# A change to a kernel

A Trainium2 kernel in raw Bass. Each change is traced through the code before it is run; then its result is given, and at the end why.

## The inputs

The reference program's inputs, by name, type and shape:

~~~text
L0_attn_x: float32 [8, 512, 128]
L0_attn_Wq: float32 [128, 128]
L0_attn_Wk: float32 [128, 128]
L0_attn_Wv: float32 [128, 128]
L0_attn_Wo: float32 [128, 128]
L0_attn_bo: float32 [128]
L0_ffn_Wr: float32 [128, 32]
L0_ffn_br: float32 [32]
L0_ffn_Wg_s: float32 [128, 64]
L0_ffn_bg_s: float32 [64]
L0_ffn_Wu_s: float32 [128, 64]
L0_ffn_bu_s: float32 [64]
L0_ffn_Wd_s: float32 [64, 128]
L0_ffn_bd_s: float32 [128]
L0_ffn_Wg: float32 [32, 128, 64]
L0_ffn_bg: float32 [32, 64]
L0_ffn_Wu: float32 [32, 128, 64]
L0_ffn_bu: float32 [32, 64]
L0_ffn_Wd: float32 [32, 64, 128]
L0_ffn_bd: float32 [32, 128]
L1_attn_w_qkv: float32 [128, 384]
L1_attn_w_out: float32 [128, 128]
L1_attn_b_out: float32 [128]
L1_attn_gamma: float32 [128]
L1_attn_beta: float32 [128]
L1_ffn_W1: float32 [8, 128, 512]
L1_ffn_b1: float32 [8, 512]
L1_ffn_W2: float32 [8, 512, 128]
L1_ffn_b2: float32 [8, 128]
L1_ffn_Wr: float32 [128, 8]
L1_ffn_br: float32 [8]
~~~

## The kernel

This version passes the check below. Parts that the changes do not touch are left out, as marked.

~~~python
from contextlib import ExitStack
import itertools
import numpy as np
import concourse.bass as bass
from concourse import mybir
ALU = mybir.AluOpType
ACT = mybir.ActivationFunctionType
AX_X = mybir.AxisListType.X
F32 = mybir.dt.float32
F32R = mybir.dt.float32r
BF16 = mybir.dt.bfloat16
U32 = mybir.dt.uint32
P = 128
D = 128
NB, S = 8, 512
NT = S // P
H, HD = 16, 8
E0, K0, I0 = 32, 8, 64
NP = E0 // 2
NPS = NP + 1
E1, I1 = 8, 512
HC = I1 // P
NJ = E1 * HC
# ... lines 24 to 26 left out
NPART = 3
GQ = D // HD
QK_ROWS = 6 * HD
GATE0, UP0, DOWN0, WR0 = 0, NPS, 2 * NPS, 3 * NPS
# ... lines 31 to 34 left out
BG, BU, BDS, BR0, B1, B2, BR1 = 0, NPS, 2 * NPS, 2 * NPS + 1, 2 * NPS + 2, 2 * NPS + 2 + NJ, 2 * NPS + 2 + NJ + E1
NBIAS = BR1 + 1
C_ID, C_NEG, C_NEGT, C_SEL0, C_SEL1 = 0, P, 2 * P, 3 * P, 3 * P + NP * P
NCONST = C_SEL1 + E1 * P
C_OSEL = NCONST
NCONST_ALL = C_OSEL + 4 * (HD + 1)
# ... lines 41 to 46 stand in the diff
LOAD1 = NW1 * P // (NW1_LOADS * NB)
VC = HD + 1
QUAD = 4
NQ = H // QUAD
NBLK = S // 32
ONE = 1
ROUND = 16
DOWNS = ("down0", "down1", "down2")
TAIL = {
# ... lines 56 to 66 left out
    ("ffn1", "attn1"): ((0, "pe", "pv_last"), (0, "dve", "half"), (0, "dve", "fin"), (3, "act", "aT_hi"),
                        (3, "dve", "aT_lo"), (5, "pe", "proj"), (7, "dve", "y_norm"), (8, "pool", "y_rstd"), (10, "dve", "y_scale"), (11, "pool", "y_add")),
}
# ... lines 70 to 82 stand in the diff
    "attn0": (None, 4, 4, 5, 6, 6, 7, 8, 8),
    "ffn1": (14, 17, 17, 18, 19, 19, 20, 21, 21),
# ... lines 85 to 91 stand in the diff
NS1 = NQ * NT
# ... lines 93 to 111 left out
class Steps:
    def __init__(self, sem, per):
        self.sem, self.per = sem, per
    def begin(self, visit):
        self.base, self.k = visit * self.per, 0
    def mark(self, ins):
        ins.then_inc(self.sem, 1)
        self.k += 1
        return self.base + self.k
    def end(self):
        assert self.k == self.per, (self.k, self.per)
# ... lines 123 to 126 left out
        def sb(name, shape, dt, stack=part):
            return alloc(name, shape, dt, stack)
# ... lines 129 to 136 left out
        self.attn = sb(which + "_attn", [P, NBLK, PC], F32)
# ... lines 138 to 148 left out
def build(nc, x_in, w0, w1, wa, biases, bd3, rows, consts, out, scratch, mixed):
    nc.disable_value_cache = True
    ctx = ExitStack()
    with ctx:
        def sb(name, shape, dt, stack=ctx):
            return stack.enter_context(nc.sbuf_tensor(name, shape, dt))
        def sem(name):
            return ctx.enter_context(nc.semaphore(name))
        x = sb("x", [P, NB * NT, D], F32)
        wa_hi, wa_lo = sb("wa_hi", [P, 2, 4, P], F32R), sb("wa_lo", [P, 2, 4, P], F32R)
        bias = sb("bias", [P, NBIAS], F32)
# ... lines 160 to 167 stand in the diff
        stats, mv = sb("stats", [P, NT, 6], F32), sb("mv", [P, NT, 2], F32)
        ve, rstd = sb("ve", [P, NT], F32), sb("rstd", [P, NT], F32)
        y_stats, y_mv = sb("y_stats", [P, NT, 6], F32), sb("y_mv", [P, NT, 2], F32)
# ... lines 171 to 177 stand in the diff
        m8 = sb("m8", [P, NT, 8], F32)
        i8 = sb("i8", [P, NT, 8], U32)
# ... lines 180 to 186 stand in the diff
        w0_hi, w0_lo = sb("w0_hi", [P, NW0, P], F32R), sb("w0_lo", [P, NW0, P], F32R)
        aT_mix = mixed_sb
        with ExitStack() as part:
            mem0 = AttnMemory("attn0", sb, part)
# ... lines 191 to 205 stand in the diff
        with ExitStack() as part:
            probs = sb("probs", [P, PRING, QUAD, S], F32, part)
# ... lines 208 to 214 stand in the diff
        w_in = [sem(f"w_in{i}") for i in range(4)]
        w_hi_done, w_lo_done = sem("w_hi_done"), sem("w_lo_done")
        w1_in, w1_hi_done, w1_lo_done = sem("w1_in"), sem("w1_hi_done"), sem("w1_lo_done")
        const_ready, pool_init = sem("const_ready"), sem("pool_init")
        ln_steps = Steps(sem("ln_steps"), 13)
# ... lines 220 to 237 stand in the diff
        init0, init1 = Steps(sem("init0_steps"), 3), Steps(sem("init1_steps"), 3)
        s_ready, k_zeroed, mx_zeroed = sem("s_ready"), sem("k_zeroed"), sem("mx_zeroed")
        s_used, neg_max = sem("s_used"), Steps(sem("neg_max_steps"), 2)
        q_ps, q_full = sem("q_ps"), sem("q_full")
        st_ready, p0_full, p0_masked, pv0_done = map(sem, ("st_ready", "p0_full", "p0_masked", "pv0_done"))
        s1_ps, p1_ready, pv1_done = sem("s1_ps"), [sem(f"p1_ready{j}") for j in range(QUAD)], sem("pv1_done")
        o_turned, eps_added, rden_ready, attn_ready = map(sem, ("o_turned", "eps_added", "rden_ready", "attn_ready"))
# ... lines 245 to 249 left out
        loads = []
        for src, hi, lo, n in ((w0, w0_hi, w0_lo, NW0 * P), (wa, wa_hi, wa_lo, 8 * P)):
            hif = hi.rearrange("p a b -> p (a b)") if len(hi.shape) == 3 else hi.rearrange("p a b c -> p (a b c)")
            lof = lo.rearrange("p a b -> p (a b)") if len(lo.shape) == 3 else lo.rearrange("p a b c -> p (a b c)")
# ... lines 254 to 261 stand in the diff
            def __init__(self, s, c):
                self.s, self.c, self.kind = s, c, STAGES[s]
                fixed = isinstance(c, int)
                self.first, self.last = fixed and c == 0, fixed and c == NB - 1
                self.very_first = self.first and s == 0
                self.causal = self.kind == "attn0"
                self.layer = 0 if self.causal else 1
                self.mem = {"attn0": mem0, "attn1": mem1}.get(self.kind)
                self.next_kind = STAGES[s + 1] if s + 1 < len(STAGES) else ""
                self.g_positive = not (self.first and STAGES[:s].count(self.kind) == 0)
            def stages_before(self, kind):
                return sum(a[:len(kind)] == kind for a in STAGES[:self.s])
            @property
            def G(self):
                return self.s * NB + self.c
            @property
            def g(self):
                return self.stages_before(self.kind) * NB + self.c
            @property
            def gf(self):
                return self.stages_before("ffn") * NB + (self.c if self.kind[:3] == "ffn" else 0)
            @property
            def ga(self):
                return self.stages_before("attn") * NB + self.c
            @property
            def parity(self):
                return self.c % 2
            @property
            def half(self):
                return 0 if self.kind[:4] == "attn" else self.parity
            def before(self):
                if self.first:
                    return Chunk(self.s - 1, NB - 1) if self.s else None
                return Chunk(self.s, self.c - 1)
            def after(self):
                if self.last:
                    return Chunk(self.s + 1, 0) if self.s + 1 < len(STAGES) else None
                return Chunk(self.s, self.c + 1)
        def settle(eng):
            if eng.engine not in passed:
                passed[eng.engine] = sem(f"passed{len(passed)}")
            eng.sem_inc(passed[eng.engine], 1)
        def products(eng, o, w_hi_, w_lo_, v_hi, v_lo, start=True, stop=True, **kw):
            eng.matmul(o, w_hi_, v_hi, start=start, stop=False, **kw)
            eng.matmul(o, w_hi_, v_lo, start=False, stop=False, **kw)
            return eng.matmul(o, w_lo_, v_hi, start=False, stop=stop, **kw)
        def reader(i, ring, n):
            if i >= ring:
                return i - ring + 1
            return max(r for r in range(n) if r % ring == i) + 1 - n
        def slot_steps(table, who, slot):
            return [step for at, engine, step in table if engine == who and at == slot]
        def prep_table(body_kind, kind, behind=""):
# ... lines 315 to 321 left out
        def run(eng, who, prep, tail_, main, between=None):
# ... lines 323 to 347 left out
        def xs_of(ch):
# ... lines 349 to 358 stand in the diff
            return 32 * (ch.ga + 1) + 48 * (ch.g + 1 if ch.causal else NB)
# ... lines 360 to 378 left out
        def pe_prep(eng, step, ch):
            w_hi_, w_lo_, blk, ne = (w0_hi, w0_lo, WR0, E0) if ch.kind == "ffn0" else (w1_hi, w1_lo, WR1, E1)
            if step == "turn":
                eng.wait_ge(ln_steps.sem, ch.G * 13 + 13)
                after_attn = ch.first and ch.s and STAGES[ch.s - 1][:4] == "attn"
                if ch.kind[:4] == "attn" and not ch.first or after_attn:
                    eng.wait_ge(v_ready, ch.stages_before("attn") * NB if after_attn else ch.ga)
                    if ch.kind == "attn0" and ch.before().first:
                        eng.wait_ge(x_done, ONE + ch.G - 1)
# ... lines 388 to 394 stand in the diff
            if step == "logits":
                eng.wait_ge(xnT_lo_ready, ch.G + 1)
                if ch.s == FIRST1 and ch.first:
                    eng.wait_ge(w1_lo_done, ONE + 1)
                products(eng, bank7[:, :], w_hi_[:, blk, :], w_lo_[:, blk, :],
                         xnT_hi[:, ch.half, :], xnT_lo[:, ch.half, :]).then_inc(lgT_ps, 1)
            if step == "lg":
                eng.wait_ge(lgT_ready, ch.gf + 1)
                settle(eng)
                for t in range(NT):
                    ins = eng.transpose(bank7[:, t * ne:(t + 1) * ne], lgT[0:ne, t * P:(t + 1) * P], ident[0:ne, 0:ne])
                ins.then_inc(lg_ps, 1)
            if step == "wT":
# ... lines 408 to 414 stand in the diff
            if step in ("k", "v"):
                eng.wait_ge(lo_cut, 2 * ch.ga + "qkv".index(step))
# ... lines 417 to 420 left out
            if step == "v":
                for t in range(NT):
                    ts = slice(t * P, (t + 1) * P)
                    ins = products(eng, bank7[:, ts], xnT_hi[:, ch.half, ts], xnT_lo[:, ch.half, ts],
                                   wa_hi[:, ch.layer, 2, :], wa_lo[:, ch.layer, 2, :])
                ins.then_inc(proj_ps, 1)
        def down0(eng, ch, p):
            eng.wait_ge(hi_ready, ch.g * NPS + p + 1)
# ... lines 429 to 440 stand in the diff
                eng.wait_ge(lo1p_ready, ROUND + ch.g * (NJ // 2) + j // 2 + 1)
# ... lines 442 to 447 left out
            ybank = bank[5 if e % 2 == 0 else 3]
# ... lines 449 to 478 left out
        def pe_tail(eng, step, ch):
# ... lines 480 to 485 left out
            if step == "y_tok":
                if ch.kind == "ffn0":
                    eng.wait_ge(yT_ready, ch.g + 1)
                else:
                    eng.wait_ge(acc_ready, ROUND + ch.g * E1 + E1)
# ... lines 491 to 502 stand in the diff
            if step == "pv_2":
                pv0(eng, ch, NQ - 1, 2)
            if step == "proj":
# ... lines 506 to 513 left out
                for t in range(NT):
                    ts = slice(t * P, (t + 1) * P)
                    ins = products(eng, tail_bank(ch)[:, ts], mem.aT_hi[:, ts], mem.aT_lo[:, ts],
                                   wa_hi[:, ch.layer, WO, :], wa_lo[:, ch.layer, WO, :])
# ... lines 518 to 544 stand in the diff
                        ins = eng.matmul(bank6[:, e:e + 1], w[:, DOWN1 + k, :].bitcast(F32), bias[:, B1 + k:B1 + k + 1],
                                         start=(i == 0), stop=(i == HC - 1))
                ins.then_inc(b2_ps, 1)
                eng.wait_ge(silu_ready, ROUND + ch.gf * NPS)
                eng.wait_ge(prod_ready, ROUND + ch.gf * NPS)
                eng.wait_ge(hid_ready, ROUND + ch.gf * NPS)
            behind = reader(j, 3, NJ) - 1
# ... lines 552 to 564 stand in the diff
            which = Q_FILLS[fill][0]
            return range(QUAD) if which is None else (2 * which, 2 * which + 1)
# ... lines 567 to 649 left out
        def act_prep(eng, step, ch):
            ne, br = (E0, BR0) if ch.kind == "ffn0" else (E1, BR1)
            if step == "hi":
                eng.wait_ge(xnT_ps, ONE + ch.G + 1)
# ... lines 654 to 659 stand in the diff
                src = bank7[:, 0:NT * ne].rearrange("p (t e) -> p t e", e=ne)
                eng.activation(aff[:, :, 0:ne], src, ACT.Sigmoid if ch.kind == "ffn0" else ACT.Copy).then_inc(aff_ready, 1)
            if step == "exp" and ch.kind == "ffn1":
                eng.wait_ge(mx_ready, ch.g + 1)
# ... lines 664 to 670 stand in the diff
                eng.activation(ch.mem.parts[:, i, 0, :], bank7[:, :], ACT.Copy, scale=SCALE if i == 0 else 1.0).then_inc(hi_cut, 1)
            if step == "v_out":
                eng.wait_ge(proj_ps, 3 * ch.ga + 3)
                eng.wait_ge(v_put, NQ * ch.ga)
                eng.activation(ch.mem.v_tok[:, :, :, :, :].rearrange("p t q h d -> p (t q h d)"), bank7[:, :], ACT.Copy).then_inc(v_ready, 1)
# ... lines 676 to 682 stand in the diff
                    eng.wait_ge(mix_in, 16 * (ch.g + 1))
                    eng.wait_ge(attn_ready, 2 * ch.ga + (2 if ch.last else 3))
                else:
                    eng.wait_ge(aT_ready, ch.ga + 1)
                eng.activation(mem.aT_hi[:, :], (mixed_sb if ch.causal else mem.aT)[:, :], ACT.Copy).then_inc(aT_hi_ready, 1)
        def act_ffn0(eng, ch, p):
# ... lines 689 to 698 stand in the diff
                i = W1_AT.index(p)
                eng.wait_ge(w1_in, 16 * (NW1_LOADS * ch.c + i + 1))
                eng.activation(w1_hif[:, bass.ds((NW1_LOADS * ch.c + i) * LOAD1, LOAD1)], stage_w1[:, :], ACT.Copy).then_inc(w1_hi_done, 1)
            if p == NPS - 1:
                hi_part(p)
        def act_ffn1(eng, ch, j):
# ... lines 705 to 715 stand in the diff
                eng.wait_ge(lo1p_ready, ROUND + ch.g * half + reader(i, NHID, half))
                eng.activation(hid[:, i % NHID, :], bank[j % 3][:, :], ACT.Relu, bias=bias[:, B1 + j:B1 + j + 1]).then_inc(hid1_ready, 1)
                if j == 0 and ch.s == FIRST1 and ch.first:
                    eng.wait_ge(h_used, ROUND + ch.gf * NPS)
# ... lines 720 to 790 left out
        def route0(eng, ch, part):
# ... lines 792 to 809 left out
            if part == "d":
                v = st.mark(eng.tensor_tensor(sel[:, :, :], sel[:, :, :], aff[:, :, :], ALU.not_equal))
                eng.wait_ge(st.sem, v)
# ... lines 813 to 830 stand in the diff
            st = top1
            r, w, bc = sel[:, :, 0:E1], wgt[:, :, 0:E1], over_experts
# ... lines 833 to 858 left out
            if part == "d":
                eng.wait_ge(e_ready, ch.g + 1)
                v = st.mark(eng.tensor_reduce(den[:, 0, :], w, AX_X, ALU.add))
                eng.wait_ge(st.sem, v)
# ... lines 863 to 883 stand in the diff
                eng.sem_inc(acc_ready, 1)
# ... lines 885 to 907 stand in the diff
        def dve_ffn1(eng, ch, j):
# ... lines 909 to 1007 left out
        def dve_tail(eng, step, ch):
            if step == "combine":
                combine(eng, ch, E1 - 1)
# ... lines 1011 to 1017 stand in the diff
            if step == "fin":
# ... lines 1019 to 1100 left out
        def mask(eng, ch, n):
# ... lines 1102 to 1108 left out
            eng.affine_select(tile, tile, pattern=[[0, 2 if fill < 2 else 4], [1, P]], compare_op=ALU.is_ge, fill=0.0,
                              base=0, channel_multiplier=-1).then_inc(p0_masked, 1)
        def pool_main(eng, ch, slot):
            if ch.kind == "ffn0":
# ... lines 1113 to 1115 left out
                if ch.s == FIRST1 - 1 and p in W1_AT:
                    i = W1_AT.index(p)
                    cols = bass.ds((NW1_LOADS * ch.c + i) * LOAD1, LOAD1)
# ... lines 1119 to 1125 stand in the diff
                if j % 2 == 0:
# ... lines 1127 to 1157 left out
        def heads_out(eng, ch):
            eng.wait_ge(aT_ready, ch.ga + 1)
            settle(eng)
            heads = mixed[bass.ds(ch.ga, 1), :, :].rearrange("g (a j d) s -> g j a d s", j=QUAD, d=HD)[0]
            for j in range(QUAD):
                eng.dma_start(heads[j], ch.mem.aT[PC * j:PC * (j + 1), :]).then_inc(perm_out, 16)
        def heads_back(eng, ch):
            eng.wait_ge(perm_out, 64 * (ch.ga + 1))
            settle(eng)
            eng.wait_ge(aT_lo_ready, ch.ga)
# ... lines 1168 to 1184 stand in the diff
                    read_stacks(eng, after, 0)
                if before.kind == "attn0":
# ... lines 1187 to 1191 left out
                if not ch.last:
                    for g in range(2, NQ):
                        read_stacks(eng, after, g)
            elif after is not None and after.kind[:4] == "attn":
# ... lines 1196 to 1209 stand in the diff
            for n, (src, _, _, cols) in enumerate(loads):
                if n >= 4:
                    eng.wait_ge(w_lo_done, n - 3)
                if n < len(loads) - 1:
                    eng.dma_start(stage_w[:, n % 4, 0:cols], src).then_inc(w_in[n % 4], 16)
                else:
                    eng.dma_start(stage_w[:, n % 4, 0:cols - P], src[:, 0:cols - P]).then_inc(w_in[n % 4], 16)
# ... lines 1217 to 1222 stand in the diff
                    dma_body(eng, s, c)
                dma_body(eng, s, NB - 1)
# ... lines 1225 to 1230 left out
        def _(eng):
            for counts in (lo_ready, lo1p_ready):
                eng.sem_inc(counts, ROUND)
# ... lines 1234 to 1252 stand in the diff
                elif ch.kind == "ffn1":
# ... lines 1254 to 1260 left out
        def _(eng):
            for counts in (x_done, w1_lo_done):
                eng.sem_inc(counts, ONE)
# ... lines 1264 to 1279 stand in the diff
            for n, (_, hi, lo, cols) in enumerate(loads):
                eng.wait_ge(w_hi_done, n + 1)
# ... lines 1282 to 1287 stand in the diff
                    st = init1
                    st.begin(0)
# ... lines 1290 to 1315 left out
        def _(eng):
            for counts in (xnT_ps,):
                eng.sem_inc(counts, ONE)
# ... lines 1319 to 1325 stand in the diff
                elif ch.kind == "ffn1":
# ... lines 1327 to 1340 left out
    w1 = np.concatenate([
        pad(f["L1_ffn_Wr"], P), cols(f["L1_ffn_W1"]), f["L1_ffn_W2"].reshape(NJ, P, D).transpose(1, 0, 2).reshape(P, -1)], 1)
# ... lines 1343 to 1348 left out
    bd3 = np.tile(f["L0_ffn_bd"], (NPART, 1))
    rows = np.tile(np.stack([f["L0_attn_bo"], f["L1_attn_b_out"], f["L1_attn_gamma"], f["L1_attn_beta"]])[None], (P, 1, 1))
    r = np.arange(P)
    consts = np.zeros((P, NCONST_ALL), np.float32)
# ... lines 1353 to 1358 left out
    for part in range(NPART):
# ... lines 1360 to 1376 left out
    scratch = nc.dram_tensor("parts_dram", (2 * NB, 2, H, QK_ROWS, S), BF16, kind="Internal").ap()
# ... lines 1378 to 1382 left out
~~~

## The check

Each version is built for the chip and then run in the instruction-level simulator with its race detector on. The run must end, and the outputs must be finite and agree with the reference within bounds. A version can fail by a data race, a semaphore race, a deadlock, NaN or inf, wrong values, a read of memory that it has not written, or a refusal by the build. The simulator fills memory that was never written with NaN and refuses most reads of bytes that still belong to an earlier tile.

## Change 1, to the kernel above

~~~diff
--- before.py
+++ after.py
@@ -41,6 +41,8 @@
 STAGES = ("ffn0", "attn0", "ffn0", "ffn1", "attn1", "ffn1")
 FIRST1 = 3
 LAG = 3
+NWB = 4
+NGATE = 3
 NH0, NH1 = 5, 4
 NHID = 3
 NW1_LOADS = 4
@@ -70,13 +72,13 @@
 QKV_STEPS = (("pool", "keep"), ("pe", "q"), ("act", "q_hi"), ("dve", "q_lo"), ("pe", "k"), ("act", "k_hi"), ("dve", "k_lo"), ("pe", "v"), ("act", "v_out"))
 NORM_STEPS = (("dve", "ln_a"), ("dve", "ln_b"), ("pool", "rstd"), ("dve", "xn_a"), ("dve", "xn_b"), ("pe", "turn"), ("act", "hi"), ("dve", "lo"))
 ROUTE_STEPS = (("pe", "logits"), ("act", "lgT"), ("pe", "lg"), ("act", "aff"), ("dve", "top_a"), ("dve", "top_b"), ("dve", "top_c"),
-               ("act", "exp"), ("dve", "top_d"), ("dve", "top_e"), ("pe", "wT"), ("act", "wT_out"))
+               ("act", "exp"), ("dve", "top_d"), ("pe", "wT"), ("act", "wT_out"))
 PREP = {
-    "ffn0": ((0, 1, 2, 3, 4, 6, 6, 7), (8, 8, 9, 9, 10, 11, 12, 12, 13, 14, 16, 16)),
-    "ffn0 after attn0": ((6, 6, 7, 9, 9, 10, 10, 10), (11, 11, 12, 12, 13, 13, 13, 14, 15, 15, 16, 16)),
-    "attn0": ((0, 0, 0, 1, 1, 2, 2, 3), (5, 5, 6, 6, 7, 7, 7, 8, 9, 9, 11, 11)),
-    "ffn1": ((4, 5, 6, 8, 9, 12, 12, 14), (16, 16, 18, 18, 19, 20, 21, 23, 24, 25, 28, 28)),
-    "attn1": ((0, 0, 1, 2, 2, 3, 3, 3), (8, 8, 9, 9, 10, 10, 10, 11, 12, 12, 13, 13)),
+    "ffn0": ((0, 0, 1, 2, 3, 4, 4, 5), (6, 6, 7, 7, 8, 9, 10, 10, 11, 12, 12)),
+    "ffn0 after attn0": ((4, 4, 5, 8, 8, 10, 10, 11), (12, 12, 13, 13, 13, 13, 14, 14, 14, 15, 15)),
+    "attn0": ((0, 0, 0, 1, 1, 2, 2, 3), (5, 5, 6, 6, 7, 7, 7, 8, 9, 11, 11)),
+    "ffn1": ((4, 5, 6, 8, 9, 12, 12, 14), (16, 16, 18, 18, 19, 20, 21, 23, 24, 26, 26)),
+    "attn1": ((0, 0, 1, 2, 2, 3, 3, 3), (8, 8, 9, 9, 10, 10, 10, 11, 12, 13, 13)),
 }
 QKV_AT = {
     "ffn0": (None, 11, 11, 11, 12, 12, 12, 13, 14),
@@ -85,7 +87,9 @@
     "attn1": (11, 4, 4, 4, 5, 5, 5, 7, 7),
 }
 FIRST_PUT = {"ffn0": 16, "ffn1": 25}
-W1_AT = (10, 12, 14, 16)
+W1_AT = (5, 8, 11, 14)
+W1_BEFORE = (4, 9, 12, 15)
+HEADS_AT = (5, 7)
 PC = 32
 NROW = 3
 PRING = 3
@@ -160,8 +164,7 @@
         row = sb("row", [P, 4, D], F32)
         ident_r = sb("ident", [P, P], F32R)
         ident = ident_r[:, :].bitcast(F32)
-        cbf = sb("cbf", [P, NCONST], BF16)
-        bd_parts = sb("bd_parts", [96, NPART, D], BF16)
+        cbf = sb("cbf", [P, C_SEL0], BF16)
         xn = sb("xn", [P, NT, D], F32)
         mixed_sb = sb("mixed_sb", [P, S], F32)
         xnT_hi, xnT_lo = sb("xnT_hi", [P, 2, S], F32R), sb("xnT_lo", [P, 2, S], F32R)
@@ -171,7 +174,6 @@
         rden = sb("rden", [P, 2, NBLK, 2], F32)
         y_ve, y_rstd = sb("y_ve", [P, NT], F32), sb("y_rstd", [P, NT], F32)
         mhalf = sb("mhalf", [P, NT], F32)
-        wT = sb("wT", [96, 2, S], BF16)
         yT = sb("yT", [P, S], F32)
         lgT = sb("lgT", [E0, S], F32)
         aff, sel, wgt = (sb(n, [P, NT, E0], F32) for n in ("aff", "sel", "wgt"))
@@ -180,7 +182,6 @@
         i8f = sel[:, :, E1:2 * E1]
         iota8 = sb("iota8", [P, NT, 8], F32)
         den = sb("den", [P, 2, NT], F32)
-        wparts = sb("wparts", [P, NT, NPART * E0], BF16)
         nb1, b2f = sb("nb1", [P, NJ], F32), sb("b2f", [P, E1], F32)
         with ExitStack() as part:
             mem1 = AttnMemory("attn1", sb, part)
@@ -191,15 +192,17 @@
         w1_hi, w1_lo = sb("w1_hi", [P, NW1, P], F32R), sb("w1_lo", [P, NW1, P], F32R)
         with ExitStack() as part:
             stage_w = sb("stage_w", [P, 4, LOAD], F32, part)
-            stage_c = sb("stage_c", [P, NCONST_ALL], F32, part)
-            stage_bd = sb("stage_bd", [96, 2, D], F32, part)
+            stage_c = sb("stage_c", [P, C_SEL0], F32, part)
+            stage_bd = sb("stage_bd", [96, D], F32, part)
         with ExitStack() as part:
-            gate = sb("gate", [P, 2, S], F32, part)
             prod = sb("prod", [P, 2, S], F32, part)
             hid = sb("hid", [P, NHID, S], F32, part)
             h_hi, h_lo = sb("h_hi", [P, NH0, S], F32R, part), sb("h_lo", [P, NH0, S], F32R, part)
+            gate = sb("gate", [P, S], F32, part)
+            wb = sb("wb", [P, NWB, S], F32, part)
+            hs = sb("hs", [P, S], F32, part)
             stage_w1 = sb("stage_w1", [P, LOAD1], F32, part)
-        rb, zed = gate, prod
+        zed = prod
         with ExitStack() as part:
             probs0 = sb("probs0", [P, NF, 2, S], F32, part)
             mx = sb("mx", [P, NT, P], F32R, part)
@@ -208,7 +211,6 @@
         pair = [ctx.enter_context(nc.psum_tensor(f"pair{i}", [P, 2, S], F32)) for i in range(NPAIR)]
         bank6, bank7 = (ctx.enter_context(nc.psum_tensor(f"bank{i}", [P, S], F32)) for i in (6, 7))
         bank = [pair[i // 2][:, i % 2, :] for i in range(2 * NPAIR)] + [bank6, bank7]
-        bank7h = bank7[:, :].bitcast(BF16)
         identb = cbf[:, C_ID:C_ID + P]
         neg = cbf[:, C_NEG:C_NEG + P]
         x_in_sem, small_in = sem("x_in_sem"), sem("small_in")
@@ -220,18 +222,20 @@
         rstd_ready, xnT_ps, xnT_hi_ready, xnT_lo_ready = map(sem, ("rstd_ready", "xnT_ps", "xnT_hi_ready", "xnT_lo_ready"))
         lgT_ps, lgT_ready, lg_ps, aff_ready, wT_ps, wT_ready = map(sem, (
             "lgT_ps", "lgT_ready", "lg_ps", "aff_ready", "wT_ps", "wT_ready"))
-        top0 = Steps(sem("top0_steps"), 18)
-        top1 = Steps(sem("top1_steps"), 22)
+        top0 = Steps(sem("top0_steps"), 14)
+        top1 = Steps(sem("top1_steps"), 18)
         mx_ready, e_ready = sem("mask_ready"), sem("exp_ready")
-        g_ready, u_ready, wb_ready = sem("g_ready"), sem("u_ready"), sem("wb_ready")
+        g_ready, u_ready = sem("g_ready"), sem("u_ready")
+        w_out, wb_in, hs_in, hs_zeroed = sem("w_out"), [sem(f"wb_in{i}") for i in range(NWB)], sem("hs_in"), sem("hs_zeroed")
+        bd_hi_done, bd_lo_done = sem("bd_hi_done"), sem("bd_lo_done")
         silu_ready, prod_ready, hid_ready = sem("silu_ready"), sem("prod_ready"), sem("hid_ready")
         hi_ready, lo_ready, h_used = sem("hi_ready"), sem("lo_ready"), sem("h_used")
-        y_ps, yT_ready, y_tok = sem("y_ps"), sem("yT_ready"), sem("y_tok")
+        yT_ready, y_tok = sem("yT_ready"), sem("y_tok")
         x_done = sem("x_done")
         u1_ready, hid1_ready, hi1a_ready, hi1v_ready, lo1p_ready, lo1v_ready, h1_used = map(sem, (
             "u1_ready", "hid1_ready", "hi1a_ready", "hi1v_ready", "lo1p_ready", "lo1v_ready", "h1_used"))
         b2_ps, b2_folded = sem("b2_ps"), sem("b2_folded")
-        rb_ps, rb_ready, ze_ready, acc_ready = map(sem, ("rb_ps", "rb_ready", "ze_ready", "acc_ready"))
+        ze_ready, acc_ready = map(sem, ("ze_ready", "acc_ready"))
         proj_ps, hi_cut, lo_cut, v_ready = map(sem, ("proj_ps", "hi_cut", "lo_cut", "v_ready"))
         v_put, zeroed = sem("v_put"), sem("zeroed")
         scr_w, st_in = sem("scratch_written"), [sem(f"stack_in{g}") for g in range(NQ)]
@@ -254,8 +258,10 @@
             for a in range(0, n, LOAD):
                 b = min(n, a + LOAD)
                 loads.append((src[:, a:b], hif[:, a:b], lof[:, a:b], b - a))
-        stacks = scratch.rearrange("g i h r s -> (g i h r s)").bitcast(F32).rearrange(
-            "(n i h r s) -> n i h r s", i=2, h=H, r=PC, s=S)[0]
+        areas = scratch.rearrange("g i h r s -> (g i h r s)").bitcast(F32).rearrange(
+            "(n i h r s) -> n i h r s", i=2, h=H, r=PC, s=S)
+        stacks, weights = areas[0], areas[1].rearrange("i h r s -> (i h) r s")
+        bd_rows = slice(I0, I0 + E0)
         w1_hif, w1_lof = (w.rearrange("p a b -> p (a b)") for w in (w1_hi, w1_lo))
         passed = {}
         class Chunk:
@@ -349,10 +355,12 @@
             return x[:, bass.ds(ch.c * NT, NT), :]
         def tail_bank(ch):
             return bank[4] if ch.kind == "attn1" and not ch.last else bank7
-        def y_bank(ch):
-            return bank7 if ch.kind == "ffn0" else bank6
-        def weight_bank(p):
-            return bank[4] if p % 2 == 0 else bank6
+        def gate_bank(p):
+            return bank[(0, 1, 4)[p % NGATE]]
+        def weights_in(ch, i):
+            uses = NP // NWB * 2 * ch.stages_before("ffn0") * NB + E1 // NWB * ch.stages_before("ffn1") * NB
+            mine, each = (NP // NWB, 2) if ch.kind == "ffn0" else (E1 // NWB, 1)
+            return wb_in[i % NWB], 16 * (uses + each * (mine * ch.c + i // NWB + 1))
         def row_of(i):
             return row[:, i, :].unsqueeze(1).broadcast_to([P, NT, D])
         def stacks_in(ch):
@@ -388,7 +396,9 @@
                     elif ch.kind == "attn0" or after_attn and STAGES[ch.s - 1] == "attn0":
                         eng.wait_ge(x_done, ONE + ch.G - 2)
                 elif not ch.very_first:
-                    eng.wait_ge(x_done, ONE + ch.G - 1)
+                    eng.wait_ge(wT_ready, ch.gf if ch.kind[:3] == "ffn" else ch.stages_before("ffn") * NB)
+                    if not ch.first and ch.before().first and ch.s and STAGES[ch.s - 1][:4] == "attn":
+                        eng.wait_ge(x_done, ONE + ch.G - 1)
                 for t in range(NT):
                     ins = eng.transpose(bank7[:, t * P:(t + 1) * P], xn[:, t, :], ident[:, :])
                 ins.then_inc(xnT_ps, 1)
@@ -408,7 +418,7 @@
                 st = top0 if ch.kind == "ffn0" else top1
                 eng.wait_ge(st.sem, ch.g * st.per + st.per)
                 for t in range(NT):
-                    ins = eng.transpose(bank7h[0:NPART * ne, t * P:(t + 1) * P], wparts[:, t, 0:NPART * ne], identb)
+                    ins = eng.transpose(bank7[0:ne, t * P:(t + 1) * P], wgt[:, t, 0:ne], ident[:, :])
                 ins.then_inc(wT_ps, 1)
             if step == "q":
                 eng.wait_ge(xnT_lo_ready, ch.G + 1)
@@ -429,12 +439,9 @@
             eng.wait_ge(lo_ready, ROUND + ch.g * NPS + p + 1)
             if p == 0 and ch.g_positive:
                 eng.wait_ge(yT_ready, ch.g)
-            products(eng, bank[5][:, :], w0_hi[:, DOWN0 + p, :], w0_lo[:, DOWN0 + p, :],
-                     h_hi[:, p % NH0, :], h_lo[:, p % NH0, :], start=(p == 0), stop=False).then_inc(h_used, 1)
-            if p == NPS - 1:
-                for j in range(NPART):
-                    ins = eng.matmul(bank[5][:, :], bd_parts[:, j, :], wT[:, ch.parity, :], start=False, stop=(j == NPART - 1))
-                ins.then_inc(y_ps, 1)
+            ins = products(eng, bank[5][:, :], w0_hi[:, DOWN0 + p, :], w0_lo[:, DOWN0 + p, :],
+                           h_hi[:, p % NH0, :], h_lo[:, p % NH0, :], start=(p == 0), stop=(p == NPS - 1))
+            ins.then_inc(h_used, 1)
         def down1(eng, ch, j):
             e = j // HC
             if j % 2 == 0:
@@ -491,12 +498,8 @@
                 eng.wait_ge(x_done, ONE + ch.G)
                 if ch.s == FIRST1 - 1 and ch.last or ch.s == FIRST1 and ch.first:
                     eng.wait_ge(b2_folded, 1)
-                if ch.kind == "ffn0" and ch.last and ch.next_kind == "attn0":
-                    eng.wait_ge(v_ready, ch.stages_before("attn") * NB + 1)
-                elif ch.kind == "ffn0":
-                    eng.wait_ge(wT_ready, ch.gf + 2)
                 for t in range(NT):
-                    ins = eng.transpose(y_bank(ch)[:, t * P:(t + 1) * P], yT[:, t * P:(t + 1) * P], ident[:, :])
+                    ins = eng.transpose(bank6[:, t * P:(t + 1) * P], yT[:, t * P:(t + 1) * P], ident[:, :])
                 ins.then_inc(y_tok, 1)
             if step == "pv_last":
                 pv1(eng, ch, NS1 - 1)
@@ -518,27 +521,17 @@
                 ins.then_inc(o_ps, 1)
         def pe_ffn0(eng, ch, p):
             base = ROUND + ch.g * NPS
-            eng.wait_ge(silu_ready, base + reader(p, 2, NPS))
+            eng.wait_ge(hid_ready, base + reader(p, NGATE, NPS))
             xh, xl = xnT_hi[:, ch.half, :], xnT_lo[:, ch.half, :]
-            products(eng, bank[p % 2][:, :], w0_hi[:, GATE0 + p, :], w0_lo[:, GATE0 + p, :], xh, xl).then_inc(g_ready, 1)
-            if p:
-                weight(eng, ch, p - 1)
-            eng.wait_ge(prod_ready, ROUND + ch.g * NPS + reader(p, 2, NPS))
-            products(eng, bank[2 + p % 2][:, :], w0_hi[:, UP0 + p, :], w0_lo[:, UP0 + p, :],
-                     xnT_hi[:, ch.half, :], xnT_lo[:, ch.half, :]).then_inc(u_ready, 1)
+            products(eng, gate_bank(p)[:, :], w0_hi[:, GATE0 + p, :], w0_lo[:, GATE0 + p, :], xh, xl).then_inc(g_ready, 1)
+            eng.wait_ge(prod_ready, base + reader(p, 2, NPS))
+            products(eng, bank[2 + p % 2][:, :], w0_hi[:, UP0 + p, :], w0_lo[:, UP0 + p, :], xh, xl).then_inc(u_ready, 1)
             if p >= LAG:
                 down0(eng, ch, p - LAG)
-        def weight(eng, ch, p):
-            if p == 0:
-                eng.wait_ge(wT_ready, ch.gf + 1)
-            if p == 1 and ch.first and ch.s:
-                eng.wait_ge(o_turned, 2 * ch.stages_before("attn") * NB)
-            eng.wait_ge(hid_ready, ROUND + ch.g * NPS + (p - 1 if p > 1 else p - 2))
-            eng.matmul(weight_bank(p)[:, :], cbf[0:NPART * E0, C_SEL0 + p * P:C_SEL0 + (p + 1) * P], wT[:, ch.parity, :],
-                       start=True, stop=True).then_inc(wb_ready, 1)
         def pe_ffn1(eng, ch, j):
             if j == 0 and ch.s == FIRST1 and ch.first:
                 eng.wait_ge(w1_lo_done, ONE + NW1_LOADS * NB)
+                eng.wait_ge(x_done, ONE + ch.G - 1)
                 for e in range(E1):
                     shifted = range(e * HC + 1, (e + 1) * HC, 2)
                     for i, (k, w) in enumerate(itertools.product(shifted, (w1_hi, w1_lo))):
@@ -552,13 +545,6 @@
             eng.wait_ge(lo1v_ready if behind % 2 else hid1_ready, ROUND + ch.g * (NJ // 2) + behind // 2 + 1)
             products(eng, bank[j % 3][:, :], w1_hi[:, UP1 + j, :], w1_lo[:, UP1 + j, :],
                      xnT_hi[:, ch.half, :], xnT_lo[:, ch.half, :]).then_inc(u1_ready, 1)
-            if j % HC == 1:
-                e = j // HC
-                if e == 0:
-                    eng.wait_ge(wT_ready, ch.gf + 1)
-                eng.wait_ge(rb_ready, ROUND + ch.g * E1 + e)
-                eng.matmul(bank[4][:, :], cbf[0:NPART * E1, C_SEL1 + e * P:C_SEL1 + (e + 1) * P],
-                           wT[0:NPART * E1, ch.parity, :], start=True, stop=True).then_inc(rb_ps, 1)
             if j >= LAG:
                 down1(eng, ch, j - LAG)
         def heads_in(fill):
@@ -654,6 +640,7 @@
                 eng.activation(xnT_hi[:, ch.half, :], bank7[:, :], ACT.Copy).then_inc(xnT_hi_ready, 1)
             if step == "lgT":
                 eng.wait_ge(lgT_ps, ch.gf + 1)
+                eng.wait_ge(w_out, 16 * ch.gf)
                 eng.activation(lgT[0:ne, :], bank7[0:ne, :], ACT.Identity, bias=bias[0:ne, br:br + 1]).then_inc(lgT_ready, 1)
             if step == "aff":
                 eng.wait_ge(lg_ps, ch.gf + 1)
@@ -664,7 +651,7 @@
                 eng.activation(wgt[:, :, 0:E1], sel[:, :, 0:E1], ACT.Exp).then_inc(e_ready, 1)
             if step == "wT_out":
                 eng.wait_ge(wT_ps, ch.gf + 1)
-                eng.activation(wT[0:NPART * ne, ch.parity, :], bank7h[0:NPART * ne, 0:S], ACT.Copy).then_inc(wT_ready, 1)
+                eng.activation(lgT[0:ne, :], bank7[0:ne, :], ACT.Copy).then_inc(wT_ready, 1)
             if step in ("q_hi", "k_hi"):
                 i = "qk".index(step[0])
                 eng.wait_ge(proj_ps, 3 * ch.ga + i + 1)
@@ -676,7 +663,7 @@
         def act_tail(eng, step, ch):
             mem = ch.mem
             if step == "y_out":
-                eng.wait_ge(y_ps, ch.g + 1)
+                eng.wait_ge(h_used, ROUND + (ch.g + 1) * NPS)
                 eng.activation(yT[:, :], bank[5][:, :], ACT.Identity, bias=bias[:, BDS:BDS + 1]).then_inc(yT_ready, 1)
             if step == "aT_hi":
                 if ch.causal:
@@ -689,10 +676,15 @@
             def hi_part(q):
                 eng.wait_ge(hid_ready, ROUND + ch.g * NPS + q + 1)
                 eng.wait_ge(h_used, ROUND + ch.g * NPS + reader(q, NH0, NPS))
-                eng.activation(h_hi[:, q % NH0, :], hid[:, q % NHID, :], ACT.Copy).then_inc(hi_ready, 1)
+                if q == NP:
+                    eng.wait_ge(hs_in, 16 * (ch.g + 1))
+                    eng.wait_ge(hs_zeroed, 1)
+                eng.activation(h_hi[:, q % NH0, :], hid[:, q % NHID, :] if q < NP else hs[:, :], ACT.Copy).then_inc(hi_ready, 1)
             eng.wait_ge(g_ready, ch.g * NPS + p + 1)
-            eng.wait_ge(prod_ready, ROUND + ch.g * NPS + reader(p, 2, NPS))
-            eng.activation(gate[:, p % 2, :], bank[p % 2][:, :], ACT.Silu, bias=bias[:, BG + p:BG + p + 1]).then_inc(silu_ready, 1)
+            if p == NP:
+                eng.wait_ge(hid_ready, ROUND + ch.g * NPS)
+            eng.activation(gate_bank(p)[:, :] if p < NP else gate[:, :], gate_bank(p)[:, :], ACT.Silu,
+                           bias=bias[:, BG + p:BG + p + 1]).then_inc(silu_ready, 1)
             if p >= 1:
                 hi_part(p - 1)
             if ch.s == FIRST1 - 1 and p in W1_AT:
@@ -705,11 +697,6 @@
             if j == 0 and ch.s == FIRST1 and ch.first:
                 eng.wait_ge(lo_ready, ROUND + ch.gf * NPS)
                 eng.wait_ge(h_used, ROUND + ch.gf * NPS - LAG)
-            if j % HC == 2:
-                e = j // HC
-                eng.wait_ge(rb_ps, ch.g * E1 + e + 1)
-                eng.wait_ge(ze_ready, ROUND + ch.g * E1 + reader(e, 2, E1))
-                eng.activation(rb[:, e % 2, :], bank[4][:, :], ACT.Copy).then_inc(rb_ready, 1)
             if j % 2 == 0:
                 i, half = j // 2, NJ // 2
                 eng.wait_ge(u1_ready, ch.g * NJ + j + 1)
@@ -813,18 +800,7 @@
                 v = st.mark(eng.tensor_tensor(aff[:, :, :], aff[:, :, :], den[:, 1, :].unsqueeze(2).broadcast_to([P, NT, E0]), ALU.mult))
                 eng.wait_ge(st.sem, v)
                 st.mark(eng.tensor_tensor(wgt[:, :, :], aff[:, :, :], sel[:, :, :], ALU.mult))
-            if part == "e":
-                eng.wait_ge(st.sem, st.base + st.k)
-                weight_parts(eng, st, E0)
                 st.end()
-        def weight_parts(eng, st, ne):
-            v = st.mark(eng.tensor_copy(wparts[:, :, 0:ne], wgt[:, :, 0:ne]))
-            eng.wait_ge(st.sem, v)
-            v = st.mark(eng.tensor_tensor(sel[:, :, 0:ne], wgt[:, :, 0:ne], wparts[:, :, 0:ne], ALU.subtract))
-            eng.wait_ge(st.sem, v)
-            v = st.mark(eng.tensor_copy(wparts[:, :, ne:2 * ne], sel[:, :, 0:ne]))
-            eng.wait_ge(st.sem, v)
-            st.mark(eng.tensor_tensor(wparts[:, :, 2 * ne:3 * ne], sel[:, :, 0:ne], wparts[:, :, ne:2 * ne], ALU.subtract))
         def over_experts(ap):
             return ap.broadcast_to([P, NT, E1])
         def route1(eng, ch, part):
@@ -863,21 +839,18 @@
                 v = st.mark(eng.reciprocal(den[:, 1, :], den[:, 0, :]))
                 eng.wait_ge(st.sem, v)
                 st.mark(eng.tensor_tensor(w, w, over_experts(den[:, 1, :].unsqueeze(2)), ALU.mult))
-            if part == "e":
-                eng.wait_ge(st.sem, st.base + st.k)
-                weight_parts(eng, st, E1)
                 st.end()
         def combine(eng, ch, e):
             n = ch.g * E1 + e
             eng.wait_ge(h1_used, ROUND + (ch.g * E1 + e + 1) * HC)
-            eng.wait_ge(rb_ready, ROUND + ch.g * E1 + e + 1)
+            eng.wait_ge(*weights_in(ch, e))
             eng.wait_ge(acc_ready, ROUND + ch.g * E1 + e)
             ybank = bank[5 if e % 2 == 0 else 3]
             dst = yT[:, :] if e == 0 else zed[:, e % 2, :]
             if e == 0:
                 eng.wait_ge(y_tok, ch.gf)
             settle(eng)
-            eng.scalar_tensor_tensor(dst, ybank[:, :], b2f[:, e:e + 1], rb[:, e % 2, :],
+            eng.scalar_tensor_tensor(dst, ybank[:, :], b2f[:, e:e + 1], wb[:, e % NWB, :],
                                      ALU.add, ALU.mult).then_inc(ze_ready, 1)
             eng.wait_ge(ze_ready, ROUND + ch.g * E1 + e + 1)
             if e == 0:
@@ -885,23 +858,26 @@
             else:
                 eng.tensor_tensor(yT[:, :], yT[:, :], dst, ALU.add).then_inc(acc_ready, 1)
         def dve_ffn0(eng, ch, p):
-            eng.wait_ge(silu_ready, ROUND + ch.g * NPS + p + 1)
+            base = ROUND + ch.g * NPS
             eng.wait_ge(u_ready, ch.g * NPS + p + 1)
-            eng.wait_ge(hid_ready, ROUND + ch.g * NPS + reader(p, 2, NPS))
             if p == NP:
-                eng.wait_ge(lo_ready, ROUND + ch.g * NPS + reader(p, NHID, NPS))
+                eng.wait_ge(silu_ready, base + p + 1)
+                eng.wait_ge(lo_ready, base)
+                settle(eng)
+                eng.scalar_tensor_tensor(hs[0:I0, :], bank[2 + p % 2][0:I0, :], bias[0:I0, BU + p:BU + p + 1], gate[0:I0, :],
+                                         ALU.add, ALU.mult).then_inc(hid_ready, 1)
+                eng.wait_ge(hid_ready, base + p + 1)
+                eng.sem_inc(prod_ready, 1)
+                return
+            eng.wait_ge(hid_ready, base + reader(p, 2, NPS))
+            eng.wait_ge(*weights_in(ch, p))
             settle(eng)
-            dst = prod[:, p % 2, :] if p < NP else hid[:, p % NHID, :]
-            eng.scalar_tensor_tensor(dst, bank[2 + p % 2][:, :], bias[:, BU + p:BU + p + 1],
-                                     gate[:, p % 2, :], ALU.add, ALU.mult).then_inc(prod_ready if p < NP else hid_ready, 1)
-            if p == NP:
-                eng.wait_ge(hid_ready, ROUND + ch.g * NPS + p + 1)
-                eng.sem_inc(prod_ready, 1)
-            else:
-                eng.wait_ge(prod_ready, ROUND + ch.g * NPS + p + 1)
-                eng.wait_ge(lo_ready, ROUND + ch.g * NPS + reader(p, NHID, NPS))
-                eng.wait_ge(wb_ready, ch.g * NP + p + 1)
-                eng.tensor_tensor(hid[:, p % NHID, :], weight_bank(p)[:, :], prod[:, p % 2, :], ALU.mult).then_inc(hid_ready, 1)
+            eng.scalar_tensor_tensor(prod[:, p % 2, :], bank[2 + p % 2][:, :], bias[:, BU + p:BU + p + 1], wb[:, p % NWB, :],
+                                     ALU.add, ALU.mult).then_inc(prod_ready, 1)
+            eng.wait_ge(prod_ready, base + p + 1)
+            eng.wait_ge(silu_ready, base + p + 1)
+            eng.wait_ge(lo_ready, base + (reader(p, NHID, NP) if p >= NHID else reader(p, NHID, NP) - 1))
+            eng.tensor_tensor(hid[:, p % NHID, :], gate_bank(p)[:, :], prod[:, p % 2, :], ALU.mult).then_inc(hid_ready, 1)
         def fold_bias(eng):
             eng.wait_ge(b2_ps, 1)
             eng.tensor_tensor(b2f[:, :], bank6[:, 0:E1], bias[:, B2:B2 + E1], ALU.add).then_inc(b2_folded, 1)
@@ -1011,7 +987,7 @@
             if step == "x_up":
                 eng.wait_ge(y_tok, ch.gf + 1)
                 settle(eng)
-                eng.scalar_tensor_tensor(xs_of(ch), y_bank(ch)[:, :].rearrange("p (t d) -> p t d", d=D), 0.5, xs_of(ch),
+                eng.scalar_tensor_tensor(xs_of(ch), bank6[:, :].rearrange("p (t d) -> p t d", d=D), 0.5, xs_of(ch),
                                          ALU.mult, ALU.add).then_inc(x_done, 1)
             if step == "half":
                 take_half(eng, ch, 1)
@@ -1119,7 +1095,7 @@
                     eng.wait_ge(w1_hi_done, NW1_LOADS * ch.c + i + 1)
                     eng.tensor_tensor(w1_lof[:, cols], stage_w1[:, :], w1_hif[:, cols].bitcast(F32), ALU.subtract).then_inc(w1_lo_done, 1)
                 eng.wait_ge(hi_ready, ch.g * NPS + p + 1)
-                eng.tensor_tensor(h_lo[:, p % NH0, :], hid[:, p % NHID, :], h_hi[:, p % NH0, :].bitcast(F32),
+                eng.tensor_tensor(h_lo[:, p % NH0, :], hid[:, p % NHID, :] if p < NP else hs[:, :], h_hi[:, p % NH0, :].bitcast(F32),
                                   ALU.subtract).then_inc(lo_ready, 1)
             elif ch.kind == "ffn1":
                 j = slot
@@ -1168,17 +1144,57 @@
             settle(eng)
             eng.dma_start(mixed_sb[:, :].rearrange("p (h r) -> p h r", h=H),
                           mixed[bass.ds(ch.ga, 1), :, :].rearrange("g (h d) (q r) -> g (d q) h r", d=HD, q=GQ)[0]).then_inc(mix_in, 16)
+        def store_weights(eng, ch):
+            ne = E0 if ch.kind == "ffn0" else E1
+            eng.wait_ge(wT_ready, ch.gf + 1)
+            settle(eng)
+            eng.dma_start(weights[bass.ds(ch.gf, 1), 0:ne, :].rearrange("g e s -> (g e) s"), lgT[0:ne, :]).then_inc(w_out, 16)
+        def spread(eng, ch, i):
+            if i == 0:
+                eng.wait_ge(w_out, 16 * (ch.gf + 1))
+            before = ch.before()
+            if i >= NWB:
+                if ch.kind == "ffn0":
+                    eng.wait_ge(prod_ready, ROUND + ch.g * NPS + i - NWB + 1)
+                else:
+                    eng.wait_ge(ze_ready, ROUND + ch.g * E1 + i - NWB + 1)
+            elif before is not None and before.kind == "ffn0":
+                eng.wait_ge(prod_ready, ROUND + before.g * NPS + NP - NWB + i + 1)
+            elif before is not None and before.kind == "ffn1":
+                eng.wait_ge(ze_ready, ROUND + before.g * E1 + E1 - NWB + i + 1)
+            settle(eng)
+            experts = (2 * i, 2 * i + 1) if ch.kind == "ffn0" else (i,)
+            n = P // len(experts)
+            for k, e in enumerate(experts):
+                src = weights[bass.ds(ch.gf, 1), e:e + 1, :].rearrange("g e s -> (g e) s").broadcast_to([n, S])
+                eng.dma_start(wb[n * k:n * (k + 1), i % NWB, :], src).then_inc(weights_in(ch, i)[0], 16)
+        def shared_weights(eng, ch):
+            eng.wait_ge(lo_ready, ROUND + ch.g * NPS)
+            eng.wait_ge(hs_zeroed, 1)
+            settle(eng)
+            src = weights[bass.ds(ch.gf, 1), 0:E0, :].rearrange("g e s -> (g e) s")
+            eng.dma_start(hs[bd_rows, :], src).then_inc(hs_in, 16)
+        def w1_piece(eng, ch, i):
+            eng.wait_ge(w1_lo_done, ONE + NW1_LOADS * ch.c + i)
+            eng.dma_start(stage_w1[:, :], w1[:, bass.ds((NW1_LOADS * ch.c + i) * LOAD1, LOAD1)]).then_inc(w1_in, 16)
         def dma_body(eng, s, c):
             ch = Chunk(s, c)
             before, after = ch.before(), ch.after()
-            if s == FIRST1 - 1:
-                if ch.first:
-                    heads_out(eng, before)
-                    heads_back(eng, before)
-                    eng.wait_ge(x_done, ONE + s * NB)
-                for i in range(NW1_LOADS):
-                    eng.wait_ge(w1_lo_done, ONE + NW1_LOADS * ch.c + i)
-                    eng.dma_start(stage_w1[:, :], w1[:, bass.ds((NW1_LOADS * ch.c + i) * LOAD1, LOAD1)]).then_inc(w1_in, 16)
+            if ch.kind == "ffn0":
+                for p in range(NWB, NP):
+                    if s == FIRST1 - 1 and p in W1_BEFORE:
+                        w1_piece(eng, ch, W1_BEFORE.index(p))
+                    spread(eng, ch, p)
+                    if p == NWB:
+                        shared_weights(eng, ch)
+                    if ch.first and before is not None and before.kind == "attn0":
+                        if p == HEADS_AT[0]:
+                            heads_out(eng, before)
+                        if p == HEADS_AT[1]:
+                            heads_back(eng, before)
+            if ch.kind == "ffn1":
+                for e in range(NWB, E1):
+                    spread(eng, ch, e)
             if ch.kind == "attn0":
                 if not ch.last:
                     write_stacks(eng, after)
@@ -1196,14 +1212,18 @@
                 write_stacks(eng, after)
                 for g in range(NQ):
                     read_stacks(eng, after, g)
+            if after is not None and after.kind[:3] == "ffn":
+                store_weights(eng, after)
+                for i in range(NWB):
+                    spread(eng, after, i)
         block = ctx.enter_context(nc.Block())
         @block.sync
         def _(eng):
             eng.dma_start(x[:, :, :], x_in).then_inc(x_in_sem, 16)
-            eng.dma_start(stage_c[:, :], consts).then_inc(small_in, 16)
+            eng.dma_start(stage_c[:, :], consts[:, 0:C_SEL0]).then_inc(small_in, 16)
             eng.dma_start(bias[:, :], biases).then_inc(small_in, 16)
             eng.dma_start(row[:, :, :], rows).then_inc(small_in, 16)
-            eng.dma_start(stage_bd[:, 0, :], bd3).then_inc(small_in, 16)
+            eng.dma_start(stage_bd[:, :], bd3).then_inc(small_in, 16)
             eng.wait_ge(zeroed, 2)
             for i, src in enumerate((mixed_sb, mem0.aT)):
                 eng.dma_start(stacks[i, :, NROW * HD:PC, :], src[:, :]).then_inc(scr_w, 16)
@@ -1217,6 +1237,9 @@
                     by_strip = src[:, cols - P:cols].rearrange("(g j d) n -> j g d n", j=QUAD, d=HD)
                     for j in range(QUAD):
                         eng.dma_start(stage_w[PC * j:PC * (j + 1), n % 4, cols - P:cols], by_strip[j]).then_inc(w_in[n % 4], 16)
+            store_weights(eng, Chunk(0, 0))
+            for i in range(NWB):
+                spread(eng, Chunk(0, 0), i)
             for s in range(len(STAGES)):
                 dma_body(eng, s, 0)
                 with eng.Fori(1, NB - 1) as c:
@@ -1234,19 +1257,23 @@
             eng.memset(mhalf[:, :], -0.5).then_inc(pool_init, 1)
             eng.memset(mixed_sb[:, :], 0.0).then_inc(zeroed, 1)
             eng.memset(mem0.aT[:, :], 1.0).then_inc(zeroed, 1)
+            eng.wait_ge(zeroed, 2)
+            eng.memset(hs[I0:P, :], 0.0).then_inc(hs_zeroed, 1)
             eng.wait_ge(pool_init, 1)
+            eng.wait_ge(hs_zeroed, 1)
             run(eng, "pool", pool_prep, pool_tail, pool_main)
         @block.scalar
         def _(eng):
-            for counts in (silu_ready, rb_ready, hid1_ready, p1_ready[0], p1_ready[1]):
+            for counts in (silu_ready, hid1_ready, p1_ready[0], p1_ready[1]):
                 eng.sem_inc(counts, ROUND)
             eng.wait_ge(small_in, 64)
             eng.activation(ident_r[:, :], stage_c[:, C_ID:C_ID + P], ACT.Copy).then_inc(const_ready, 1)
-            eng.activation(cbf[:, :], stage_c[:, 0:NCONST], ACT.Copy).then_inc(const_ready, 1)
+            eng.activation(cbf[:, :], stage_c[:, :], ACT.Copy).then_inc(const_ready, 1)
             for n, (_, hi, _, cols) in enumerate(loads):
                 eng.wait_ge(w_in[n % 4], 16 * (n // 4 + 1) + (16 * QUAD if n == len(loads) - 1 else 0))
                 eng.activation(hi, stage_w[:, n % 4, 0:cols], ACT.Copy).then_inc(w_hi_done, 1)
             eng.wait_ge(w_lo_done, len(loads))
+            eng.activation(w0_hi[bd_rows, DOWN0 + NP, :], stage_bd[bd_rows, :], ACT.Copy).then_inc(bd_hi_done, 1)
             def main(eng, ch, slot):
                 if ch.kind == "ffn0":
                     act_ffn0(eng, ch, slot)
@@ -1264,16 +1291,6 @@
             for counts in (prod_ready, hid_ready, ze_ready, acc_ready, lo1v_ready, p1_ready[2], p1_ready[3]):
                 eng.sem_inc(counts, ROUND)
             eng.wait_ge(small_in, 64)
-            bd_steps = Steps(sem("bd_steps"), 2 * NPART - 1)
-            bd_steps.begin(0)
-            for j in range(NPART):
-                src = stage_bd[:, 0, :] if j == 0 else stage_bd[:, 1, :]
-                v = bd_steps.mark(eng.tensor_copy(bd_parts[:, j, :], src))
-                eng.wait_ge(bd_steps.sem, v)
-                if j < NPART - 1:
-                    v = bd_steps.mark(eng.tensor_tensor(stage_bd[:, 1, :], src, bd_parts[:, j, :], ALU.subtract))
-                    eng.wait_ge(bd_steps.sem, v)
-            bd_steps.end()
             for e in range(E1):
                 eng.memset(iota8[:, :, e], float(e)).then_inc(const_ready, 1)
             eng.tensor_scalar(nb1[:, :], bias[:, B1:B1 + NJ], -1.0, None, ALU.mult).then_inc(const_ready, 1)
@@ -1282,6 +1299,9 @@
                 eng.tensor_tensor(lo, stage_w[:, n % 4, 0:cols], hi.bitcast(F32), ALU.subtract).then_inc(w_lo_done, 1)
             eng.wait_ge(x_in_sem, 16)
             eng.wait_ge(w_lo_done, len(loads))
+            eng.wait_ge(bd_hi_done, 1)
+            eng.tensor_tensor(w0_lo[bd_rows, DOWN0 + NP, :], stage_bd[bd_rows, :], w0_hi[bd_rows, DOWN0 + NP, :].bitcast(F32),
+                              ALU.subtract).then_inc(bd_lo_done, 1)
             def ones(s):
                 if s + 1 < len(STAGES) and STAGES[s + 1] == "attn1":
                     eng.wait_ge(x_done, ONE + s * NB)
@@ -1319,7 +1339,7 @@
             for counts in (h_used, h1_used, pv1_done):
                 eng.sem_inc(counts, ROUND)
             eng.wait_ge(const_ready, 2 + E1 + 1)
-            eng.wait_ge(w_lo_done, len(loads))
+            eng.wait_ge(bd_lo_done, 1)
             def main(eng, ch, slot):
                 if ch.kind == "ffn0":
                     pe_ffn0(eng, ch, slot)
~~~

### Trace

1. Hunks in order.
- Constants: `NWB`, `NGATE`, new `PREP` slots, `W1_AT`, `W1_BEFORE`, `HEADS_AT`.
- SBUF: `cbf`, `stage_c` cut to 384 columns; `bd_parts`, `wT`, `wparts` removed; `gate` becomes [P,S]; `wb`, `hs` added.
- Semaphores: `wb_in[4]`, `w_out`, `hs_in`, `hs_zeroed`, `bd_*`; `top0` 14, `top1` 18.
- DRAM: `weights` is `areas[1]`.
- PSUM: gate banks 0, 1, 4; `y_tok` on bank6; weight matmuls removed.
- PE: waits of `turn`, `y_tok`, `pe_ffn0`, the bias fold; the stop flag of `down0`.
- ACT: in-place Silu, `lgT` reused for the weights, `hi_part` of `hs`.
- DVE: multiply by `wb`, then by the gate bank.
- Pool: `h_lo` from `hs`, memset of `hs`.
- Sync: `store_weights`, `spread`, `shared_weights`, `w1_piece`, new order.
- Prologues: bd rows put into `w0_hi`/`w0_lo`.

2. Space. Growth in the ffn part is wb 8192 + hs 2048 - gate 2048 = 8192 B. Savings are cbf 3072 columns x 2 = 6144, bd_parts 768, wT 2048, wparts 768, so 9728 B. The total does not grow.

3. DRAM indexing. `areas` has 12,582,912 bf16, so 6,291,456 fp32, over 2*16*32*512 = 524,288: 12 areas. `weights` is [32, 32, 512]. `gf` runs over four ffn stages of 8 chunks, 0 to 31. It fits, and each chunk owns its own row, so DRAM has no rewrite.

4. `wb_in` counts. An ffn0 chunk uses each slot 4 times with 2 DMAs, an ffn1 chunk twice with one. For stage 0, c=0, i=0 the value is 32; i=4 gives 64; c=1, i=0 gives 16*2*5=160, after 128 for chunk 0. At stage 3 `uses` = 4*2*2*8 = 128, and i=0 gives 16*129. Can the next use raise a slot's semaphore early? `spread` for i waits `prod_ready` at i-3, and that product waited for slot i-4's full count. This closes both the overwrite and the semaphore question. Across chunks, `NP - NWB + i + 1` is 13 to 16, the last readers of slots 0 to 3. For ffn1, `ze_ready` at 5 to 8 does the same.

5. `lgT` reuse. ACT writes weights to `lgT` after `wT_ps`, which follows the PE's read in `lg`. `store_weights` waits `wT_ready` gf+1; the next `lgT` waits `w_out` 16*gf. Does that deadlock? Sync stores chunk G+1 at the end of body G, after spread 15, which needs product 11 of G. ACT's own `w_out` wait for that store comes only at slot 6 or later of G+1. Closed. Transposing `wgt` fp32 into `bank7[0:ne]` with fp32 `ident` keeps the dtypes consistent.

6. Gate ring. `reader(p,3,17)`: p=0 gives -1 (previous p=15, bank 0), p=1 gives 0 (p=16, bank 1), p=2 gives -2 (p=14, bank 4), p=3 gives 1. Each waits for the `hid_ready` of the bank's last reader. Up banks use `prod_ready` with ring 2, which `sem_inc(prod_ready, 1)` at p=16 keeps at 17 per chunk. The `hid` product has one PSUM and one SBUF input, and the first product likewise; the Trainium skill's PSUM page permits one PSUM tensor input to VectorE. In-place Silu writes fp32 to PSUM, also legal there.

7. `hid` ring. With shared p=16 gone from it, the ring runs over 16. p=0: reader 0, minus 1, is base-1 = previous count 16, index 15. p=1: base-3, count 14, index 13. p=2: base-2, index 14. p=3: base+1. All right.

8. `hs` and bd. Rows 0:64 come from DVE, 64:96 from the DMA, 96:128 from the memset. `w0_hi[64:96, DOWN0+16]` gets bd from the third copy in `bd3`; PE waits `bd_lo_done`. `hi_part(16)` waits `hid_ready`, `hs_in` and `hs_zeroed`. Overwrite by the next chunk waits `lo_ready` base. `gate` is rewritten only after `hid_ready` base. `hs` sits at byte 40960 of its part. Does it alias early staging? `stage_w` takes 16*LOAD bytes plus 2048; LOAD is left out, so this cannot be totalled. Against attention, `probs` takes 24576 B, below `wb` at 32768; `probs0` depends on the omitted NF.

9. bank7 and bank6. Since y leaves bank7, `turn` needs the preceding `wT_out`, and waits `wT_ready` at gf. After an attention stage the second chunk's `turn` also waits `x_done` for the tail in bank7. Could `xnT_hi` be overwritten too soon without the old `x_done`? The PE finishes matmuls in program order, and `xnT_ps` comes after chunk G-2's reads of that half; closed. On bank6, `y_tok` waits `x_done` of all earlier chunks. The fold at stage 3 writes bank6 after the new `x_done` ONE+G-1 wait, and the last ffn0 `y_tok` waits `b2_folded`. Attn0's first bank6 use stands in omitted lines.

10. Steps. `top0` 18-4=14 and `top1` 22-4=18; `st.end()` moves into part "d". `const_ready` 2+8+1 is unchanged. The cut `cbf` still holds `identb`, `neg` and the third block.

11. W1 loading. The old body waited for `heads_out`, `heads_back` and `x_done` before the first piece. Now piece 0 goes to `stage_w1` before spread 4, and ACT at slot 5 writes `w1_hi` columns 0:260, given NW1=65. `w1_hi` may reuse mem0's bytes. Which ones? Chunk 0's four pieces cover only bytes 0 to 4159 of `w1_hi` and of `w1_lo` (33280 further on). The tensors declared ahead of `attn` in `AttnMemory` are omitted. If those are the query/key stacks, their score matmuls precede ACT's exponentials and the write is ordered; if `aT` lay there, it would race. The printed lines do not settle this.

12. Order on sync against `W1_AT` 5, 8, 11, 14: pieces 0 to 3 issue before spreads 4, 9, 12, 15, after spreads 8, 11, 14, needing products 4, 7, 10 of index. Each is earlier than the ACT slot using the piece, and `w1_lo_done` ONE+4c+i follows Pool's earlier slot. No cycle. `heads_out` after spread 5 and `heads_back` after spread 7 need attn0 tail events; the `prod_ready` waits ahead of them need indices 1 and 3. DVE's eighth product needs spread 8, behind `heads_back`; its awaited `aT_lo_ready` counts only earlier chunks. The exact tail slots are omitted, yet `aT_ready` comes from tail steps with early slots.

13. Weighing. All printed rings, counts and operand rules close. The riskiest new access is the early write to `w1_hi` over mem0, closed only if the first mem0 bytes are dead; next are `hs`'s place against staging and bank6 at the start of attn0. No printed line shows a failure, so the forecast is a pass, with a data race as the main alternative.

Verdict before the run: it passes the check (chance of passing: 66 in 100).

### Result

The version passed the check. It also gave the right result on a Trainium2 chip.

## Why change 1 passed

A near version failed with a data race:

~~~text
RaceCondition: Serialization hazard (Pool instruction with Q7 core 4 writing SBUF partitions 64-79 then Pool instruction with Q7 core 0 writing SBUF partitions 64-79): the earlier instruction is Pool instruction #7 and engine Pool is only synchronized with Pool instructions through #4 when the current instruction issues; two Q7 cores both reading, or both writing, the same 16 SBUF partitions at the same time can corrupt data and hang the Pool engine (seen on trn2 hardware). Make the Pool engine wait for the earlier instruction's completion before it issues the current one.
Earlier instruction:
[cut]
~~~

From that version to this one:

~~~diff
--- before.py
+++ after.py
@@ -1258,6 +1258,8 @@
             eng.memset(mixed_sb[:, :], 0.0).then_inc(zeroed, 1)
             eng.memset(mem0.aT[:, :], 1.0).then_inc(zeroed, 1)
+            eng.wait_ge(zeroed, 2)
             eng.memset(hs[I0:P, :], 0.0).then_inc(hs_zeroed, 1)
             eng.wait_ge(pool_init, 1)
+            eng.wait_ge(hs_zeroed, 1)
             run(eng, "pool", pool_prep, pool_tail, pool_main)
         @block.scalar
~~~

The easiest place to break is the new Pool start-up line `eng.memset(hs[I0:P, :], 0.0)`. It starts at partition 64, so its Q7 core 0 writes partitions 64-79. The memsets just before it, on `mixed_sb[:, :]` and `mem0.aT[:, :]`, start at partition 0, so there core 4 writes 64-79.

The Trainium skill's GPSIMD page says that consecutive Pool instructions are not a barrier between cores, and warns of stale reads. The message supplies the wider rule that decides here: two cores both writing the same 16 partitions can corrupt data and hang Pool, unless Pool waits for the earlier completion. The message names partitions, so different tensors do not excuse the pair.

The near version lacked both waits and failed on exactly core 4, then core 0, at 64-79. The cut text does not name the pair; instruction #7 is likely the `mem0.aT` memset. `eng.wait_ge(zeroed, 2)` orders the memsets of `mixed_sb` and `mem0.aT` before the `hs` one. `eng.wait_ge(hs_zeroed, 1)` before `run(...)` guards the opposite order, core 0 and then core 4 of a later Pool instruction starting at partition 0. A version without only that second wait was not run.

The trace in hindsight. The forecast was right, but no step reached the place the near version broke. Step 8 noted "96:128 from the memset" and never asked which Q7 cores write there or what runs beside it on Pool. Step 13's "All printed rings, counts and operand rules close" therefore claimed more than the trace had checked: the printed waits do close the start-64 memset after start-0 memsets, but no step tested that pair.

Step 12 is false in "DVE's eighth product needs spread 8": `weights_in(ch, 8)` guards index 8, the ninth product. Its conclusion stands.

Steps 8, 9, 11 and 12 rested partly on left-out lines: `LOAD`, `NF`, attn0's bank6 use, the layout of mem0 and tail slots. The run shows no failure the check detects from these, and the chip run gave the right result; neither names the line that closes them.

To carry over. When a change adds a Pool compute instruction that starts at a partition other than 0, map its Q7 cores from its start partition and check that a wait on completion or an explicit drain of Pool stands between it and each Pool instruction before or after it in which a different core reads the same 16 partitions that it reads, or writes the same 16 partitions that it writes.
